# A change to a kernel

A Trainium2 kernel in raw Bass. Each change is traced through the code before it is run; then its result is given, and at the end why.

## The inputs

The reference program's inputs, by name, type and shape:

~~~text
x: float32 [8, 256, 256]
ctx_1024: float32 [8, 256, 256]
mask_BxS2_ff1: float32 [8, 256]
g_xattn: float32 [2]
g_ffn: float32 [2]
L0_ffn_Wg: float32 [256, 16]
L0_ffn_bg: float32 [16]
L0_ffn_W1: float32 [16, 256, 1024]
L0_ffn_b1: float32 [16, 1024]
L0_ffn_W2: float32 [16, 1024, 256]
L0_ffn_b2: float32 [16, 256]
L1_xattn_wq: float32 [256, 256]
L1_xattn_wk: float32 [256, 256]
L1_xattn_wv: float32 [256, 256]
L1_xattn_ln_gamma: float32 [256]
L1_xattn_ln_beta: float32 [256]
L1_xattn_dense_w: float32 [256, 256]
L1_xattn_dense_b: float32 [256]
L1_ffn_rn_g: float32 [256]
L1_ffn_rn_b: float32 [256]
L1_ffn_router_w: float32 [8, 256]
L1_ffn_router_b: float32 [8]
L1_ffn_ln_g: float32 [8, 256]
L1_ffn_ln_b: float32 [8, 256]
L1_ffn_w1: float32 [8, 256, 1024]
L1_ffn_b1: float32 [8, 1024]
L1_ffn_w2: float32 [8, 1024, 256]
L1_ffn_b2: float32 [8, 256]
~~~

## The kernel

This version passes the check below. Parts that the changes do not touch are left out, as marked.

~~~python
from contextlib import ExitStack
import numpy as np
import concourse.bass as bass
from concourse import mybir
F32, BF16, I32 = mybir.dt.float32, mybir.dt.bfloat16, mybir.dt.int32
ACT = mybir.ActivationFunctionType
ALU = mybir.AluOpType
AX = mybir.AxisListType
P = 128
B, S, D = 8, 256, 256
NT = B * S // P
H, DH = 16, 16
# ... lines 13 to 45 left out
        if e.engine in TICKS:
# ... lines 47 to 62 left out
def attention(nc, top, a, K):
# ... lines 64 to 66 left out
    with ExitStack() as ctx:
        sb = lambda n, s, d: ctx.enter_context(nc.sbuf_tensor("a_" + n, s, d))
        ps = lambda n, s, d: ctx.enter_context(nc.psum_tensor(n, s, d))
# ... lines 70 to 106 left out
        s_s2, s_e, s_pv, s_oe, s_ot, s_n = (sem(n) for n in ("s_s2", "s_e", "s_pv", "s_oe", "s_ot", "s_n"))
# ... lines 108 to 257 left out
        def _(e):
            def normalise(n):
                wait(e, s_tt, (n - 2).times(1, 1))
                for c in range(2):
                    t = n.tile() + c
                    e.activation(qn[:, n.mod(2), c:c + 1, :], x_sb[:, bass.ds(t, 1), P * n.mod(2):P * n.mod(2) + P],
                                 ACT.Identity, bias=nmr[:, bass.ds(t, 1)], scale=rstd[:, bass.ds(t, 1)]).then_inc(s_qn, 1)
            def evac(m, g):
# ... lines 266 to 268 left out
                e.activation(ot[:], O[:, 0:S], ACT.Copy).then_inc(s_oe, 1)
# ... lines 270 to 274 left out
            def step(n):
                m, u = n - 2, n + 2
                first = n.reg is None and n.c < 0
                if first:
                    if n.c == -1:
                        e.wait_ge(s_nm, 2)
                    normalise(n + 3)
# ... lines 282 to 293 left out
                if n.reg is None and n.c == 0:
                    normalise(n + 3)
# ... lines 296 to 312 left out
                if u.prepared() and not first and not (n.reg is None and n.c == 0):
                    normalise(n + 3)
            e.wait_ge(s_nm, 1)
            e.wait_ge(s_cst, 5)
            normalise(Unit(0))
# ... lines 318 to 392 left out
        def _(e):
# ... lines 394 to 447 left out
            def out_transposes(m, g):
                wait(e, s_oe, m.times(2, g + 1))
# ... lines 450 to 508 left out
def layer_norm_rows(sem, name, x_sb, tmp, twice=False, eps=1e-5, before=None):
# ... lines 510 to 563 left out
    def act_ahead(e, t, out_sb):
        ahead = 6
        for u in range(ahead if t == 0 else 0):
            act(e, u, out_sb)
        if t + ahead < NT:
            act(e, t + ahead, out_sb)
# ... lines 570 to 577 left out
def keep_clock(e, bank, K, n):
    for _ in range(n):
        e.matmul(bank, K["onesb"][:], K["onesb"][:, 0:1].to_broadcast([P, bank.shape[1]]), start=True, stop=True)
# ... lines 581 to 588 left out
def expert_tiles(nc, sem, pre, K, tiles, rows_dram, y_dram, table, func, cols, load, load_small, side=None):
# ... lines 590 to 593 left out
    with ExitStack() as ctx:
        sb = lambda n, s, d: ctx.enter_context(nc.sbuf_tensor(pre + n, s, d))
        ps = lambda n, s, d: ctx.enter_context(nc.psum_tensor(pre + n, s, d))
# ... lines 597 to 746 left out
def top2_tiles(nc, sem, K, table, cols, load, load_small, out, s_gt):
# ... lines 748 to 751 left out
    with ExitStack() as ctx:
        sb = lambda n, s: ctx.enter_context(nc.sbuf_tensor("e1_" + n, s, F32))
        ps = lambda n, s: ctx.enter_context(nc.psum_tensor("e1_" + n, s, F32))
# ... lines 755 to 772 left out
        with nc.Block() as block:
# ... lines 774 to 795 left out
            def _(e):
# ... lines 797 to 823 left out
                keep_clock(e, Y[0][:], K, 12)
# ... lines 825 to 937 left out
def switch_layer(nc, sem, a, K):
    x_sb, gates = K["x"], K["gates"]
    with ExitStack() as ctx:
# ... lines 941 to 947 left out
        with ExitStack() as c2:
# ... lines 949 to 976 left out
            with nc.Block() as block:
# ... lines 978 to 999 left out
                def _(e):
# ... lines 1001 to 1021 left out
                    keep_clock(e, C[:], K, 12)
# ... lines 1023 to 1028 left out
                    keep_clock(e, C[:], K, 12)
# ... lines 1030 to 1093 left out
        self.a, self.K, self.key = a, K, rows
# ... lines 1095 to 1243 left out
        e.wait_ge(self.s_kf, 5 * t + 4)
        e.tensor_scalar(self.key[:, t, :], self.tk[:, r, 0:D], 0.0, EPS_K, ALU.max, ALU.add).then_inc(self.s_kz, 1)
    def vector_head(self, e):
        e.wait_ge(self.s_w, self.n_w)
        e.wait_ge(self.s_kc, 2)
        for t in range(LEAD):
            self.moments(e, t)
    def vector(self, e, n, means):
        if n == 1:
            self.centre(e, means)
        if n + LEAD < NT:
            self.moments(e, n + LEAD)
        if n + LEAD - 1 < NT:
            self.complete(e, n + LEAD - 1)
    def pool(self, e, n):
        if n == 0:
            e.wait_ge(self.s_kr, NT)
            e.memset(self.values[:, :, 0:1], 1.0)
            e.memset(self.values[:, :, VW - 1:VW], 1.0)
        if n < NT:
            t = n
            em = self.ccol[:, t:t + 1]
            e.wait_ge(self.s_kz, t + 1)
            e.wait_ge(self.s_kf, 5 * t + 5)
            e.tensor_scalar(self.key[:, t, :], self.key[:, t, :], em, None, ALU.mult)
            e.tensor_scalar(self.value(t), self.tk[:, t % 2, D:2 * D], em, None, ALU.mult).then_inc(self.s_kd, 1)
EPS_K, EPS_LN = 1e-6, 1e-6
HW = P + HU
ROWS = NT + 4
VW = D + 2
LEAD = 2
Y0_GROUPS = ((0, 2), (2, 6), (6, NT))
VSLOTS = 17
N_COL = NJ + 4
R_B1, R_G, R_B, R_W, R_RG, R_RB, R_END = 0, 64, 80, 96, 112, 114, 116
EPS_Z = 1e-5
def linear_attention(nc, sem, a, K, out):
    x_sb, gates, lin = K["x"], K["gates"], K["lin"]
    wq, wd, db, gam, bet = lin.wq, lin.wd, lin.db, lin.gam, lin.bet
    with ExitStack() as ctx:
        sb = lambda n, s, d=F32: ctx.enter_context(nc.sbuf_tensor("c_" + n, s, d))
        ps = lambda n: ctx.enter_context(nc.psum_tensor("c_" + n, [P, 512], F32))
        y0, s_y0 = lin.y0, lin.s_y0
        headm, mask = sb("headm", [P, HU]), sb("mask", [P, HW])
        bd = sb("bd", [P, B, 2, HW])
        dbt, dbr = sb("dbt", [1, 3, D], BF16), sb("dbr", [1, D])
        xT = sb("xT", [P, 2, 2, P])
        st = sb("st", [P, 4, 2, 6])
        mvx, mvu = sb("mvx", [P, 2, 2]), sb("mvu", [P, 2, 2])
        rs = sb("rs", [P, 2, 1])
        qh = sb("qh", [P, 2, D])
        qT, qr = sb("qT", [P, 2, 2, P]), sb("qr", [P, 2, 2, P])
        zr = sb("zr", [P, 2, 2, HU])
        att, mixed = sb("att", [P, 4, D]), sb("mixed", [P, 4, D])
        aT = sb("aT", [P, 2, 2, P])
        dn = sb("dn", [P, 2, D])
        st2, mv2, rs2 = sb("st2", [P, 2, 6]), sb("mv2", [P, 2, 2]), sb("rs2", [P, 2, 1])
        eps = sb("eps", [P, 3])
        top = K["top"]
        raw, colT, rb = sb("raw", [R_END, P]), sb("colT", [P, R_END]), sb("rb", [P, E1])
        onesq, wr, wb = sb("onesq", [P, P]), sb("wr", [P, 2, E1]), sb("wb", [P, 2, E1])
        rbw = sb("rbw", [P, E1])
        std, mvd, rd = sb("std", [P, NT, 6]), sb("mvd", [P, NT, 2]), sb("rd", [P, NT, 1])
        z, zT = K["z"], sb("zT", [P, 4, 2, P])
        flat = nc.dram_tensor("c_flat", [B, H, S, DH], F32, kind="Internal").ap()
        TX, QT, OT, AT = (ps(n) for n in ("TX", "QT", "OT", "AT"))
        params = AT[:, 0:R_END]
        AT = AT[:, 0:2 * HW].rearrange("p (h w) -> p h w", h=2)
        UB, DNB = ([ps(f"{n}{i}") for i in range(2)] for n in ("U", "DN"))
        U, DN = ([v[:, 0:D] for v in ring] for ring in (UB, DNB))
        banks = DNB
        ZT, LG = [TX[:, 0:D], UB[1][:, 0:D]], UB[0][:, 0:NT * E1].rearrange("p (t e) -> p t e", e=E1)
        s_raw, s_cl, s_wr, s_rbm, s_rb = (sem("c_" + n) for n in ("raw", "cl", "wr", "rbm", "rbw"))
        s_ds, s_rz, s_zi, s_zz, s_zt, s_ze, s_lg, s_lge = (
            sem("c_" + n) for n in ("ds", "rz", "zi", "zz", "zt", "ze", "lg", "lge"))
        s_fl = [sem(f"c_fl{i}") for i in range(2)]
        s_mi = [sem(f"c_mi{i}") for i in range(4)]
        s_vq, s_sq, s_s2 = sem("c_vq"), sem("c_sq"), sem("c_s2")
        (s_cst, s_gb, s_db, s_kv, s_bd, s_ad, s_tx, s_xe, s_u, s_bn, s_rc, s_ap, s_qt, s_qe, s_rl, s_at, s_z, s_an, s_ot, s_oe,
         s_dd, s_d2, s_r2, s_dn, s_gm, s_x2) = (sem("c_" + n) for n in (
# ... lines 1324 to 1332 stand in the diff
                half = lambda n: a["L1_ffn_" + n].rearrange("e (k i) -> (e k) i", i=P)
                line = lambda n: a["L1_ffn_" + n].rearrange("(k i) -> k i", i=P)
                e.dma_start(raw[R_B1:R_G, :], a["L1_ffn_b1"].rearrange("e (j i) -> (e j) i", i=P)).then_inc(s_raw, 16)
                e.dma_start(raw[R_G:R_B, :], half("ln_g")).then_inc(s_raw, 16)
                e.dma_start(raw[R_B:R_W, :], half("ln_b")).then_inc(s_raw, 16)
                e.dma_start(raw[R_W:R_RG, :], half("router_w")).then_inc(s_raw, 16)
                e.dma_start(raw[R_RG:R_RB, :], line("rn_g")).then_inc(s_raw, 16)
                e.dma_start(raw[R_RB:R_END, :], line("rn_b")).then_inc(s_raw, 16)
                e.dma_start(rb[:], a["L1_ffn_router_b"].rearrange("(o n) -> o n", o=1).to_broadcast([P, E1])).then_inc(s_raw, 16)
                for b in range(B):
                    for t in (2 * b, 2 * b + 1):
                        e.wait_ge(s_an, t + 1)
                        e.dma_start(flat[b, :, P * (t % 2):P * (t % 2) + P, :].rearrange("h n d -> n h d"),
                                    att[:, t % 4, :].rearrange("p (h d) -> p h d", d=DH)).then_inc(s_fl[b % 2], 16)
                    e.wait_ge(s_fl[b % 2], 32 * (b // 2 + 1))
                    for t in (2 * b, 2 * b + 1):
                        wait(e, s_ot, t - 3)
                        e.dma_start(mixed[:, t % 4, :],
                                    flat[b].rearrange("h (r i) d -> (h r) (i d)", i=DH)[P * (t % 2):P * (t % 2) + P, :]
                                    ).then_inc(s_mi[t % 4], 16)
                store_rows(e, out.rearrange("b s d -> (b s) d"), x_sb, s_x2, K["s_kept"])
                store_rows(e, K["rows"], z, s_zz, K["s_kept"])
            @block.gpsimd
            def _(e):
                c = Chain(e, s_cst)
                c(e.memset(headm[:], 1.0))
                c(e.affine_select(out=headm[:], in_=headm[:], compare_op=ALU.is_ge, fill=0.0, base=0,
                                  pattern=[[-DH, HU]], channel_multiplier=1))
                c(e.affine_select(out=headm[:], in_=headm[:], compare_op=ALU.is_ge, fill=0.0, base=DH - 1,
                                  pattern=[[DH, HU]], channel_multiplier=-1))
                c(e.tensor_copy(mask[:, 0:P].rearrange("p (h d) -> p h d", d=DH),
                                headm[:].unsqueeze(2).to_broadcast([P, HU, DH])))
                c(e.tensor_copy(mask[:, P:HW], headm[:]))
                c(e.memset(eps[:, 0:1], EPS_LN * 1e-5))
                c(e.memset(eps[:, 1:2], EPS_LN))
                c(e.memset(eps[:, 2:3], EPS_Z * EPS_Z))
                c(e.memset(onesq[:], 1.0))
                assert c.count == 9
                d = Chain(e, s_db)
                d(e.tensor_copy(dbt[:, 0, :], db[:]))
                d(e.tensor_tensor(dbr[:], db[:], dbt[:, 0, :], ALU.subtract))
                d(e.tensor_copy(dbt[:, 1, :], dbr[:]))
                d(e.tensor_tensor(dbt[:, 2, :], dbr[:], dbt[:, 1, :], ALU.subtract))
                assert d.count == 4
                e.wait_ge(s_gb, 2)
                def rectified(t):
                    r = t % 2
                    e.wait_ge(s_qe, t + 1)
                    wait(e, s_at, t - 1)
                    e.tensor_scalar(qr[:, r], qT[:, r], 0.0, EPS_K, ALU.max, ALU.add).then_inc(s_rl, 1)
                def scaled(t):
                    r = t % 2
                    e.wait_ge(s_dn, t + 1)
                    e.tensor_tensor(dn[:, r], dn[:, r], gam[:], ALU.mult).then_inc(s_gm, 1)
                    e.wait_ge(s_gm, 2 * t + 1)
                    e.tensor_tensor(dn[:, r], dn[:, r], bet[:], ALU.add).then_inc(s_gm, 1)
                def columns():
                    e.wait_ge(s_cl, 2)
                    for dst, r0, n in ((0, R_B1, NJ), (NJ, R_G, 2), (NJ + 2, R_B, 2)):
                        e.tensor_copy(top["par"][:, :, dst:dst + n], colT[:, r0:r0 + n * E1].rearrange("p (e n) -> p e n", n=n))
                    for k in range(2):
                        for dst, r0 in ((wr, R_RG), (wb, R_RB)):
                            i = e.tensor_scalar(dst[:, k, :], colT[:, R_W + k:R_RG:2], colT[:, r0 + k:r0 + k + 1], None, ALU.mult)
                    i.then_inc(s_wr, 1)
                for i in range(END):
                    if i == 4:
                        columns()
                    if 0 <= i - 3 < NT:
                        rectified(i - 3)
                    if 0 <= i - LAG - 1 < NT:
                        scaled(i - LAG - 1)
            @block.tensor
            def _(e):
                def key_values(b):
                    wait(e, s_bd, 2 * (b - 1))
                    for h in range(2):
                        for c in range(2):
                            t = 2 * b + c
                            i = e.matmul(banks[b % 2][:, 0:P + 1] if h == 0 else banks[b % 2][:, D:D + P + 1],
                                         lin.key[:, t, P * h:P * h + P],
                                         lin.values[:, lin.slot(t), (P + 1) * h:(P + 1) * h + P + 1],
                                         start=(c == 0), stop=(c == 1))
                    i.then_inc(s_kv, 1)
                def turn_x(t):
                    e.wait_ge(s_ad, t + 1)
                    wait(e, s_xe, t)
                    for k in range(2):
                        i = e.transpose(TX[:, P * k:P * k + P], x_sb[:, t, P * k:P * k + P], K["identf"][:])
                    i.then_inc(s_tx, 1)
                def queries(t):
                    e.wait_ge(s_xe, t + 1)
                    wait(e, s_ap, t - 1)
                    for k in range(2):
                        i = e.matmul(U[t % 2], xT[:, t % 2, k, :], wq[:, k, :], start=(k == 0), stop=(k == 1))
                    i.then_inc(s_u, 1)
                def turn_q(t):
                    e.wait_ge(s_ap, t + 1)
                    wait(e, s_qe, t)
                    for h in range(2):
                        i = e.transpose(QT[:, P * h:P * h + P], qh[:, t % 2, P * h:P * h + P], K["identf"][:])
                    i.then_inc(s_qt, 1)
                def attend(t):
                    e.wait_ge(s_rl, t + 1)
                    e.wait_ge(s_bd, 2 * (t // 2 + 1))
                    e.wait_ge(s_cl, 2)
                    wait(e, s_an, t)
                    for h in range(2):
                        i = e.matmul(AT[:, h, :], qr[:, t % 2, h, :], bd[:, t // 2, h, :], start=True, stop=True)
                    i.then_inc(s_at, 1)
                def turn_out(t):
                    e.wait_ge(s_mi[t % 4], 16 * (t // 4 + 1))
                    wait(e, s_oe, t)
# ... lines 1445 to 1454 stand in the diff
                    for j in range(3):
                        i = e.matmul(DN[t % 2], K["onesb"][0:1, :], dbt[0:1, j, :], start=False, stop=(j == 2))
                    i.then_inc(s_dd, 1)
                def turn_params():
                    e.wait_ge(s_raw, 16 * 7)
                    e.transpose(params, raw[:], K["identf"][0:R_END, 0:R_END]).then_inc(s_cl, 1)
                def router_bias():
                    e.wait_ge(s_wr, 1)
                    e.wait_ge(s_cst, 9)
                    e.wait_ge(s_bd, 2 * (B - 1))
                    for k in range(2):
                        i = e.matmul(DNB[0][:, 0:E1], onesq[:], wb[:, k, :], start=(k == 0), stop=(k == 1))
                    i.then_inc(s_rbm, 1)
                def turn_z(t):
                    e.wait_ge(s_zz, t + 1)
                    wait(e, s_ze, t - 1)
                    for k in range(2):
                        i = e.transpose(ZT[t % 2][:, P * k:P * k + P], z[:, t, P * k:P * k + P], K["identf"][:])
                    i.then_inc(s_zt, 1)
                def logits(t):
                    e.wait_ge(s_ze, t + 1)
                    for k in range(2):
                        i = e.matmul(LG[:, t, :], zT[:, t % 4, k, :], wr[:, k, :], start=(k == 0), stop=(k == 1))
# ... lines 1478 to 1487 stand in the diff
                        attend(i - 4)
                    if 0 <= i - LAG < NT:
                        turn_out(i - LAG)
                    if 0 <= i - 3 < NT:
                        turn_q(i - 3)
                    if 0 <= i - 1 < NT:
                        queries(i - 1)
                    if i == 2:
                        turn_params()
                    if i == 8:
                        router_bias()
                    if i + 1 < B:
                        key_values(i + 1)
                    for t in tiles_at(i - 2):
                        logits(t)
                    for t in tiles_at(i - 1):
                        turn_z(t)
            @block.scalar
            def _(e):
                e.wait_ge(s_cst, 9)
                def move_x(t):
                    e.wait_ge(s_tx, t + 1)
                    wait(e, s_u, t - 1)
                    e.activation(xT[:, t % 2].rearrange("p k t -> p (k t)"), TX[:, 0:D], ACT.Copy).then_inc(s_xe, 1)
                def apply(t):
                    e.wait_ge(s_rc, t + 1)
                    wait(e, s_qt, t - 1)
                    e.activation(qh[:, t % 2, :], U[t % 2], ACT.Copy, scale=rs[:, t % 2]).then_inc(s_ap, 1)
                def move_q(t):
                    e.wait_ge(s_qt, t + 1)
                    wait(e, s_rl, t - 1)
                    for h in range(2):
                        i = e.activation(qT[:, t % 2, h, :], QT[:, P * h:P * h + P], ACT.Identity,
                                         bias=lin.ccol[:, NT + 2 + h:NT + 3 + h], scale=lin.ccol[:, NT + h:NT + h + 1])
                    i.then_inc(s_qe, 1)
                def root(t):
                    e.wait_ge(s_vq, t + 1)
                    e.activation(rs[:, t % 2], rs[:, t % 2], ACT.Sqrt, bias=eps[:, 0:1]).then_inc(s_sq, 1)
                def root_out(t):
                    e.wait_ge(s_d2, 2 * t + 2)
                    e.activation(rs2[:, t % 2], mv2[:, t % 2, 1:2], ACT.Sqrt, bias=eps[:, 1:2]).then_inc(s_s2, 1)
                def move_out(t):
                    e.wait_ge(s_ot, t + 1)
                    wait(e, s_dd, t - 1)
                    e.activation(aT[:, t % 2].rearrange("p k t -> p (k t)"), OT[:, 0:D], ACT.Copy).then_inc(s_oe, 1)
                def apply_out(t):
                    e.wait_ge(s_r2, t + 1)
                    wait(e, s_x2, t - 1)
                    e.activation(dn[:, t % 2, :], DN[t % 2], ACT.Copy, scale=rs2[:, t % 2]).then_inc(s_dn, 1)
                def root_z(t):
                    e.wait_ge(s_ds, 2 * t + 2)
                    e.activation(rd[:, t], mvd[:, t, 1:2], ACT.Sqrt, bias=eps[:, 2:3], scale=1.0 + EPS_Z).then_inc(s_rz, 1)
                def move_z(t):
                    e.wait_ge(s_zt, t + 1)
                    wait(e, s_lg, t - 3)
                    e.activation(zT[:, t % 4].rearrange("p k t -> p (k t)"), ZT[t % 2], ACT.Copy).then_inc(s_ze, 1)
                for i in range(END):
                    if 0 <= i - 1 < NT:
                        move_x(i - 1)
                    if 0 <= i - LAG - 1 < NT:
                        root_out(i - LAG - 1)
                    if 0 <= i - 2 < NT:
                        root(i - 2)
                    if 0 <= i - LAG < NT:
                        move_out(i - LAG)
                    if 0 <= i - 2 < NT:
                        apply(i - 2)
                    if 0 <= i - 3 < NT:
                        move_q(i - 3)
                    if 0 <= i - LAG - 1 < NT:
                        apply_out(i - LAG - 1)
                    if i == 2:
                        e.wait_ge(s_cl, 1)
                        e.activation(colT[:], params, ACT.Copy).then_inc(s_cl, 1)
                    for t in tiles_at(i - 1):
                        move_z(t)
                    for t in tiles_at(i):
                        root_z(t)
            @block.vector
            def _(e):
                def block_diagonal(b):
                    e.wait_ge(s_kv, b + 1)
                    for h in range(2):
                        v, z = ((banks[b % 2][:, 1:P + 1], banks[b % 2][:, 0:1]) if h == 0 else
                                (banks[b % 2][:, D:D + P], banks[b % 2][:, D + P:D + P + 1]))
                        e.tensor_tensor(bd[:, b, h, 0:P], v, mask[:, 0:P], ALU.mult)
                        e.tensor_scalar(bd[:, b, h, P:HW], mask[:, P:HW], z, None, ALU.mult).then_inc(s_bd, 1)
                def add_expert(t):
                    for (t0, t1), s in zip(Y0_GROUPS, s_y0):
                        if t == t0:
                            e.wait_ge(s, 16)
                    e.scalar_tensor_tensor(x_sb[:, t, :], y0[:, t, :], K["gk0"][:, t:t + 1], x_sb[:, t, :], ALU.mult, ALU.add
                                           ).then_inc(s_ad, 1)
                def measure_x(t):
                    e.wait_ge(s_ad, t + 1)
                    e.bn_stats(st[:, t % 4, 0, :], x_sb[:, t, :]).then_inc(s_bn, 1)
                def measure(t):
                    r = t % 2
                    e.wait_ge(s_u, t + 1)
                    e.bn_stats(st[:, t % 4, 1, :], U[r]).then_inc(s_bn, 1)
                    first = 4 * t + 1 + min(2, NT - t)
                    e.wait_ge(s_bn, first - 1)
                    e.bn_aggr(mvx[:, r, :], st[:, t % 4, 0, :]).then_inc(s_bn, 1)
                    e.wait_ge(s_bn, first)
                    e.bn_aggr(mvu[:, r, :], st[:, t % 4, 1, :]).then_inc(s_bn, 1)
                    e.wait_ge(s_bn, first + 2)
                    wait(e, s_ap, t - 1)
                    e.scalar_tensor_tensor(rs[:, r], mvx[:, r, 1:2], EPS_LN, mvu[:, r, 1:2], ALU.mult, ALU.add).then_inc(s_vq, 1)
                def inverse(t):
                    e.wait_ge(s_sq, t + 1)
                    e.reciprocal(rs[:, t % 2], rs[:, t % 2]).then_inc(s_rc, 1)
                def inverse_out(t):
                    e.wait_ge(s_s2, t + 1)
                    e.reciprocal(rs2[:, t % 2], rs2[:, t % 2]).then_inc(s_r2, 1)
                def divide(t):
                    r = t % 2
                    e.wait_ge(s_at, t + 1)
                    if t >= 4:
                        e.wait_ge(s_fl[(t // 2) % 2], 32 * (t // 4))
                    e.tensor_scalar(zr[:, r], AT[:, :, P:HW], EPS_K, None, ALU.add).then_inc(s_z, 1)
                    e.wait_ge(s_z, 2 * t + 1)
                    e.reciprocal(zr[:, r], zr[:, r]).then_inc(s_z, 1)
                    e.wait_ge(s_z, 2 * t + 2)
                    e.tensor_tensor(att[:, t % 4, :].rearrange("p (h g d) -> p h g d", h=2, d=DH),
                                    AT[:, :, 0:P].rearrange("p h (g d) -> p h g d", d=DH),
                                    zr[:, r].unsqueeze(3).to_broadcast([P, 2, HU, DH]), ALU.mult).then_inc(s_an, 1)
                def measure_out(t):
                    e.wait_ge(s_dd, t + 1)
                    e.bn_stats(st2[:, t % 2, :], DN[t % 2]).then_inc(s_d2, 1)
                    e.wait_ge(s_d2, 2 * t + 1)
                    e.bn_aggr(mv2[:, t % 2, :], st2[:, t % 2, :]).then_inc(s_d2, 1)
                def finish(t):
                    e.wait_ge(s_gm, 2 * t + 2)
                    e.tensor_tensor(x_sb[:, t, :], x_sb[:, t, :], dn[:, t % 2, :], ALU.add).then_inc(s_x2, 1)
                for w in (gam, bet):
                    e.tensor_scalar(w[:], w[:], gates[:, 3:4], None, ALU.mult).then_inc(s_gb, 1)
                def measure_z(t):
                    e.wait_ge(s_x2, t + 1)
                    e.bn_stats(std[:, t, :], x_sb[:, t, :]).then_inc(s_ds, 1)
                    e.wait_ge(s_ds, 2 * t + 1)
                    e.bn_aggr(mvd[:, t, :], std[:, t, :]).then_inc(s_ds, 1)
                def normalise(t):
                    e.wait_ge(s_rz, t + 1)
                    e.reciprocal(rd[:, t], rd[:, t]).then_inc(s_zi, 1)
                    e.wait_ge(s_zi, t + 1)
                    e.tensor_scalar(z[:, t, :], x_sb[:, t, :], mvd[:, t, 0:1], rd[:, t], ALU.subtract, ALU.mult).then_inc(s_zz, 1)
                e.wait_ge(s_cst, 5)
                for i in range(END):
# ... lines 1636 to 1642 stand in the diff
                        add_expert(i)
                    if i < NT:
                        measure_x(i)
                    if i < B:
                        block_diagonal(i)
                    if 0 <= i - 2 < NT:
                        inverse(i - 2)
                    if 0 <= i - LAG - 1 < NT:
                        inverse_out(i - LAG - 1)
                    if 0 <= i - 4 < NT:
                        divide(i - 4)
                    if 0 <= i - LAG - 2 < NT:
                        finish(i - LAG - 2)
                    if i == 8:
                        e.wait_ge(s_raw, 16 * 7)
                        e.wait_ge(s_rbm, 1)
# ... lines 1659 to 1664 stand in the diff
                e.wait_ge(s_lge, 1)
def top2_layer(nc, sem, a, K, out):
    x_sb, gates = K["x"], K["gates"]
    par, lg = K["top"]["par"], K["top"]["lg"]
    with ExitStack() as ctx:
        sb = lambda n, s, d=F32: ctx.enter_context(nc.sbuf_tensor("d_" + n, s, d))
        table = sb("table", [P, SLOTS, 3], I32)
        etab = sb("etab", [P, 2, SLOTS], I32)
        gT = sb("gT", [2 * NT, P])
        s_rt, s_et = sem("d_rt"), sem("d_et")
        s_od, s_gc, s_gt = sem("d_od"), sem("d_gc"), sem("d_gt")
        s_sd = [sem("d_scaled_act"), sem("d_scaled_pool")]
        def entry(e, n, k, top):
            return e.value_load(etab[0:1, k, bass.ds(n.times(1), 1)], min_val=0, max_val=top)
        def load(e, n, second, dst, s, free):
            x, new = entry(e, n, 0, E1 - 1), entry(e, n, 1, 1)
            if second:
                src = a["L1_ffn_w2"].rearrange("e (j p) d -> p (e j) d", p=P)[:, bass.ds(x * NJ, NJ), :]
            else:
                src = a["L1_ffn_w1"].rearrange("e (k p) f -> p (e k) f", p=P)[:, bass.ds(x * 2, 2), :]
            free()
            e.dma_start(dst, src, **({} if n.reg is None and n.c < 2 else {"cond": new})).then_inc(s, 16)
        def load_small(e, n, col, s_col, b2, s_b2):
            x = entry(e, n, 0, E1 - 1)
            e.dma_start(col, par[:, bass.ds(x, 1), :]).then_inc(s_col, 16)
            e.dma_start(b2, a["L1_ffn_b2"][bass.ds(x, 1), :].to_broadcast([P, D])).then_inc(s_b2, 16)
        with ExitStack() as c2:
            sb2 = lambda n, s, d=F32: c2.enter_context(nc.sbuf_tensor("d_" + n, s, d))
            ps2 = lambda n, s, d=F32: c2.enter_context(nc.psum_tensor("d_" + n, s, d))
            w, iw, cb = (sb2(n, [P, NT, E1]) for n in ("w", "iw", "cb"))
            ohs, w2 = sb2("ohs", [P, 2, NT, E1]), sb2("w2", [P, 2, NT, E1])
            oh = [ohs[:, i] for i in range(2)]
            both = sb2("both", [P, NT, E1], BF16)
            asum = sb2("asum", [P, E1], BF16)
            t1 = sb2("t1", [P, 12, NT])
            gcat = sb2("gcat", [P, 2, NT])
            t8 = sb2("t8", [P, 6, E1])
            i8 = sb2("i8", [P, 2, E1], I32)
            HALF = (SLOTS + 1) // 2
            sf = sb2("sf", [P, 2 * HALF, E1])
            sg = sb2("sg", [P, SLOTS, E1])
            es = sb2("es", [P, 2, SLOTS])
            place = sb2("place", [P, P])
            part, ttile = sb2("part", [P, NT]), [sb2(f"ttile{i}", [P, NT]) for i in range(2)]
            si, sj = sb2("si", [P, 2, NT], I32), sb2("sj", [P, 2, NT], I32)
            s1, stl, spos = (sb2(n, [P, 2, NT]) for n in ("s1", "stl", "spos"))
            ohp = [sb2(f"ohp{i}", [P, NT, P], BF16) for i in range(2)]
            rhs = [sb2(f"rhs{i}", [P, NT, 3, SLOTS], BF16) for i in range(2)]
            lf = sb2("lf", [P, 2, SLOTS])
            li = sb2("li", [P, SLOTS], I32)
            F, L, C, G = (ps2(n, [P, 512]) for n in ("F", "L", "C", "G"))
            Cv = C[:, 0:NT * E1].rearrange("p (t e) -> p t e", e=E1)
            s_cn, s_ex, s_r2, s_io = (sem("d_" + n) for n in ("cn", "ex", "r2", "io"))
            N_IO = 6
            AT_BOTH, AT_DIFF, AT_GATES = 14, 15, 2
            with nc.Block() as block:
                @block.sync
                def _(e):
                    e.wait_ge(s_et, 1)
                    for n in range(2):
                        load(e, Unit(n), 0, K["w1"][:, n], K["s_w1"][n], lambda: None)
                        load(e, Unit(n), 1, K["w2"][:, n], K["s_w2"][n], lambda: None)
                    e.wait_ge(s_gc, 2)
                    e.dma_start(K["gate2"].rearrange("(o p) d -> o (p d)", p=P), gT[:]).then_inc(s_gt, 16)
                    e.wait_ge(K["s_kept"], 32 * (NT // GT))
                @block.gpsimd
                def _(e):
                    e.iota(iw[:], pattern=[[0, NT], [-1, E1]], base=E1, channel_multiplier=0,
                           allow_small_or_imprecise_dtypes=True).then_inc(s_io, 1)
                    number_rows(e, place, part, ttile[0], 0, s_io)
                    e.iota(ttile[1][:], pattern=[[1, NT]], base=NT, channel_multiplier=0,
                           allow_small_or_imprecise_dtypes=True).then_inc(s_io, 1)
                    e.iota(sf[:], pattern=[[1, HALF], [HALF, 2], [0, E1]], base=0, channel_multiplier=0,
                           allow_small_or_imprecise_dtypes=True).then_inc(s_io, 1)
                    for k in range(2):
                        e.wait_ge(s_rt, k + 1)
                        list_scaled(e, rhs[k], None, ttile[k][:], s_sd[1])
                @block.tensor
                def _(e):
                    keep_clock(e, C[:], K, 20)
# ... lines 1745 to 1747 left out
                    keep_clock(e, F[:], K, 20)
# ... lines 1749 to 1756 left out
                    keep_clock(e, F[:], K, 12)
# ... lines 1758 to 1850 left out
        K = {"x": sb("x_sb", [P, NT + 2, D], F32), "ctx": sb("ctx_sb", [P, NT + 2, D], F32),
             "gates": sb("gates", [P, 8], F32)}
# ... lines 1853 to 1902 left out
~~~

## The check

Each version is built for the chip and then run in the instruction-level simulator with its race detector on. The run must end, and the outputs must be finite and agree with the reference within bounds. A version can fail by a data race, a semaphore race, a deadlock, NaN or inf, wrong values, a read of memory that it has not written, or a refusal by the build. The simulator fills memory that was never written with NaN and refuses most reads of bytes that still belong to an earlier tile.

## Change 1, to the kernel above

~~~diff
--- before.py
+++ after.py
@@ -1324,9 +1324,9 @@
              "cst", "gb", "dbt", "kv", "bd", "ad", "tx", "xe", "u", "bn", "rc", "ap", "qt", "qe", "rl", "at", "z", "an", "ot", "oe",
              "dd", "d2", "r2", "dn", "gm", "x2"))
         LAG = 8
-        END = NT + LAG + 5
+        END = NT + LAG + 4
         def tiles_at(i):
-            return [t for t in range(NT) if max(t + LAG + 3, NT + 1 + t // 2) == i]
+            return [t for t in range(NT) if max(t + LAG + 2, NT + 1 + t // 2) == i]
         with nc.Block() as block:
             @block.sync
             def _(e):
@@ -1445,10 +1445,11 @@
                     for h in range(2):
                         i = e.transpose(OT[:, P * h:P * h + P], mixed[:, t % 4, P * h:P * h + P], K["identf"][:])
                     i.then_inc(s_ot, 1)
-                def dense(t):
-                    e.wait_ge(s_oe, t + 1)
+                def dense(t, ahead):
                     wait(e, s_dn, t - 1)
                     e.wait_ge(s_rb, 1)
+                    keep_clock(e, DNB[t % 2][:], K, ahead)
+                    e.wait_ge(s_oe, t + 1)
                     e.wait_ge(s_bd, 2 * B)
                     for k in range(2):
                         e.matmul(DN[t % 2], aT[:, t % 2, k, :], wd[:, k, :], start=(k == 0), stop=False)
@@ -1478,10 +1479,10 @@
                     i.then_inc(s_lg, 1)
                 key_values(0)
                 for i in range(END):
-                    if i >= NT + LAG:
-                        keep_clock(e, QT[:], K, 2)
+                    if i > NT + LAG:
+                        keep_clock(e, QT[:], K, 4)
                     if 0 <= i - LAG - 1 < NT:
-                        dense(i - LAG - 1)
+                        dense(i - LAG - 1, 0 if i < NT else 4 if i < NT + 2 else 2)
                     if 0 <= i - 1 < NT:
                         turn_x(i - 1)
                     if 0 <= i - 4 < NT:
@@ -1636,7 +1637,8 @@
                     if 0 <= i - LAG - 1 < NT:
                         measure_out(i - LAG - 1)
                     for t in tiles_at(i - 1):
-                        normalise(t)
+                        if t < NT - 2:
+                            normalise(t)
                     if 0 <= i - 2 < NT:
                         measure(i - 2)
                     if i < NT:
@@ -1659,6 +1661,8 @@
                         e.tensor_tensor(rbw[:], DNB[0][:, 0:E1], rb[:], ALU.add).then_inc(s_rb, 1)
                     for t in tiles_at(i):
                         measure_z(t)
+                        if t >= NT - 2:
+                            normalise(t)
                 e.wait_ge(s_lg, NT)
                 e.wait_ge(s_rb, 1)
                 e.tensor_tensor(top["lg"][:], LG, rbw[:].unsqueeze(1).to_broadcast([P, NT, E1]), ALU.add).then_inc(s_lge, 1)
~~~

### Trace

1. Hunks in order.
 - `END` falls from `NT + LAG + 5` = 29 to 28. `tiles_at` uses `t + LAG + 2` instead of `t + LAG + 3`. This shifts measure_z, root_z, normalise, turn_z, move_z and logits.
 - `dense(t, ahead)` adds `keep_clock` on the whole bank `DNB[t % 2]`, after the `s_dn` and `s_rb` waits. The `s_oe` wait moves behind it, while the `s_bd` wait stays behind it.
 - The tensor loop's QT `keep_clock` starts at i = 25 instead of 24, with 4 matmuls instead of 2. `ahead` is 0 for i < 16, 4 for i = 16 and 17, then 2.
 - On the vector queue, `normalise` for t = 14 and 15 leaves the start of the next iteration and follows its own `measure_z`.

2. The schedule, with NT = 16 and LAG = 8, is max(t + 10, 17 + t//2). Tiles 0,1 fall at 17; 2,3 at 18; 4,5 at 19; 6,7 at 20; 8,9 at 21; 10,11 at 22; 12,13 at 23; 14 at 24; 15 at 25. Formerly 13, 14 and 15 were at 24, 25 and 26, and the rest are unchanged. The furthest consumer is `logits` at `tiles_at(i - 2)`, so tile 15 is at i = 27. `range(28)` ends at 27, so `s_lg` reaches 16 and `e.wait_ge(s_lg, NT)` is met. gpsimd's last work is `scaled(15)` at i = 24. No call is dropped by the shorter loop.

3. Does `measure_z` now come before the `finish` it waits for on its own queue? `finish(i - 10)` stands earlier in the body. Tile 13 has finish and measure_z both at i = 23, tile 14 both at 24, and tile 15 both at 25. `e.wait_ge(s_x2, t + 1)` therefore waits for an instruction already issued. A shift of one more would have hung. This closes with no iteration to spare.

4. Does each normalise run exactly once and in order? Tiles 12 and 13 run at i = 24 from `tiles_at(23)`. Tile 14 runs at the end of i = 24, and at i = 25 the first loop sees it and skips it. Tile 15 runs at the end of i = 25 and is skipped at 26. The order is 0 to 15, so `e.wait_ge(s_zi, t + 1)` and the `s_zz` counts keep their meaning.

5. Can the inline normalise form a cycle? Vector i = 24 ends on `e.wait_ge(s_rz, 15)`, which needs scalar `root_z(14)` at the end of scalar i = 24. Scalar first passes these:
 - `root_out(15)`: `s_d2` 32, from `measure_out(15)` at the start of vector i = 24.
 - `apply_out(15)`: `s_r2` 16, from `inverse_out(15)` in vector i = 24, before the block; and `s_x2` 14, from finish(13) at 23.
 - `move_z(12)` and `move_z(13)`: `s_zt` 13 and 14, `s_lg` 9 and 10.

 The transposes for 12 and 13 are in tensor i = 24. They wait `s_zz` 13 and 14 from vector normalise(12) and (13), which precede the blocking wait, and `s_ze` 11 and 12 from scalar i = 23. `s_lg` 10 comes from logits(9) at tensor i = 23.
 Tensor i = 24 first runs `dense(15)`: `s_dn` 14 from apply_out(13) at scalar 22, and `s_oe` 16 from move_out(15) at scalar 23. Then logits(10) and (11) need `s_ze` 11 and 12. All are earlier. `root_z(14)` itself needs `s_ds` 30, already issued by measure_z(14). No cycle.

6. The same for i = 25. Vector finish(15) needs `s_gm` 32 from gpsimd i = 24, which needs `s_dn` 16 from scalar i = 24. It then issues measure_z(15) and waits `s_rz` 16. Scalar i = 25 runs move_z(14), needing `s_zt` 15 and `s_lg` 11, then root_z(15). Tensor i = 25 runs the QT fill, logits(12) and (13) on `s_ze` 13 and 14 from scalar 24, and turn_z(14) on `s_zz` 15 from the end of vector 24 and `s_ze` 13. None waits on normalise(15). At tensor 26, logits(14) needs `s_ze` 15 and turn_z(15) needs `s_zz` 16. Scalar 26 then does move_z(15), and tensor 27 logits(15) on `s_ze` 16. It drains.

7. Same-engine hazards around the inline normalise: `rd[:, 14]` is written by scalar and reached through `s_rz`. `mvd[:, 14, 0:1]` is written by `bn_aggr` on the vector queue and read there soon after. The Trainium skill's VectorE page warns that its DRAIN does not protect a same-engine read-after-write. Here scalar's root_z waited on `s_ds` 30, bn_aggr's completion, before it raised `s_rz` to 15, which vector waits on. `rd` between reciprocal and tensor_scalar is guarded by `s_zi`. `x_sb[:, 14]` is guarded by the `s_x2` wait in measure_z. All ordered.

8. Are the rings still safe with 12 and 13 paired? turn_z(13) rewrites `UB[1]` after `s_ze` 12, which means move_z(11) finished reading. turn_z(14) rewrites TX after `s_ze` 13, and turn_z(15) waits for 14. The four-deep `zT` is held by `wait(e, s_lg, t - 3)`: move_z(15) writes slot 3 after `s_lg` 12, so after logits(11). These waits are by count and do not depend on the iteration.

9. The fill in `DNB[t % 2]` spans 512 columns, more than `DN`'s 256. Who else reads that bank?
 - `apply_out(t - 2)` reads DN: `wait(e, s_dn, t - 1)` stands before the fill.
 - `measure_out(t - 2)`'s bn_stats: it precedes `s_d2`, `s_s2`, `s_r2` and so the same apply_out, covered transitively.
 - The router bias in `DNB[0][:, 0:E1]` is read into `rbw`: `e.wait_ge(s_rb, 1)` stands before the fill.
 - `block_diagonal` reads columns up to D + 128, and the `s_bd` wait now stands after the fill. The suspicion is an overwrite of key-value sums. Real fills start at i = 16, t = 7. dense(0) at i = 9 on the same queue already passed `e.wait_ge(s_bd, 2 * B)`, and `ahead` is 0 for t = 0 to 6. Closed by `0 if i < NT`.

10. After the fill, does dense accumulate on ones? Its first real matmul has `start=(k == 0)`, which on the skill's PSUM page clears the written-bits of the bank and overwrites. The later four add over the same 256 columns. The fill's remains beyond D are never read again, since key_values ended at i = 6. Tensor writes land in issue order by the same page. While the fill writes one DN bank, vector or scalar may read the other, which is a separate bank.

11. Operands: `DNB[t % 2][:]` is [P, 512] fp32, one bank of 2 KiB. The moving operand is 512 columns of bf16 `onesb`, the same form as the fill on `QT[:]`. `aT` is read only after `s_oe` t + 1, which still precedes the real matmuls. Delaying that wait past the fill exposes nothing, since the fill reads only `onesb`.

12. QT fill from i = 25: the last reader is move_q(15). attend(15) at tensor i = 19 waited `s_rl` 16, which gpsimd raises only after `s_qe` 16. The read has ended before any fill. More matmuls change only time.

13. Weighing: the riskiest new access is the full-bank fill in `DNB` ahead of the `s_bd` wait. It is closed by dense(0)'s earlier `e.wait_ge(s_bd, 2 * B)` on the same queue, with `s_dn` and `s_rb` ahead of the fill. The tight inline normalise has no cycle, and no count is lost. The forecast is a pass.

Verdict before the run: it passes the check (chance of passing: 95 in 100).

### Result

The version passed the check. It also gave the right result on a Trainium2 chip.

## Why change 1 passed

A near version failed with a data race:

~~~text
PsumBankConflict: PSUM bank conflict (core 0): Activation READ(c_TX) and the earlier PE WRITE(c_TX) both use PSUM bank 0, partitions 0-31, and nothing orders them: the earlier instruction is PE instruction #2297 and engine Activation is only synchronized with PE instructions through #2293.
Prior Instruction I-5554 :  PE Matmult out=[dt.float32@c_TX_set+256:[[512, 128], [1, 256]]] in=[dt.bfloat16@onesb_set:[[128, 128], [0, 256]], dt.bfloat16@onesb_set:[[128, 128], [1, 128]]] start_tensor_calc=True stop_tensor_calc=True tile_size=(128, 128) tile_position=(0, 0) 
[cut]
~~~

From that version to this one:

~~~diff
--- before.py
+++ after.py
@@ -1446,8 +1446,9 @@
                         i = e.transpose(OT[:, P * h:P * h + P], mixed[:, t % 4, P * h:P * h + P], K["identf"][:])
                     i.then_inc(s_ot, 1)
-                def dense(t):
-                    e.wait_ge(s_oe, t + 1)
+                def dense(t, ahead):
                     wait(e, s_dn, t - 1)
                     e.wait_ge(s_rb, 1)
+                    keep_clock(e, DNB[t % 2][:], K, ahead)
+                    e.wait_ge(s_oe, t + 1)
                     e.wait_ge(s_bd, 2 * B)
                     for k in range(2):
@@ -1479,8 +1480,8 @@
                 key_values(0)
                 for i in range(END):
-                    if i >= NT:
-                        keep_clock(e, TX[:, D:2 * D], K, 4 if i < NT + 2 or i >= NT + LAG else 2)
+                    if i > NT + LAG:
+                        keep_clock(e, QT[:], K, 4)
                     if 0 <= i - LAG - 1 < NT:
-                        dense(i - LAG - 1)
+                        dense(i - LAG - 1, 0 if i < NT else 4 if i < NT + 2 else 2)
                     if 0 <= i - 1 < NT:
                         turn_x(i - 1)
~~~

The easiest break was a clock-keeping fill written into a PSUM bank that another engine still reads. In the near version, `keep_clock(e, TX[:, D:2 * D], K, ...)` ran from `i >= NT` with no wait before it. Its columns are disjoint from `TX[:, 0:D]`, but the bank is the same. The message reports exactly that: an Activation read of `c_TX` against a PE write at `c_TX_set+256`, unordered after #2293.

The message does not name the iteration. The first pair that no wait orders is `move_z(0)` against the two fills at i = 19, so that is the likely one. If #2293 is the last transpose of `turn_z(0)` and waits are not counted, the two transposes of `turn_z(1)` and the two fills reach #2297. `move_z(14)` against the four fills at i = 26 would give the same distance, but it comes later.

The passing version's fills leave TX alone. In `dense`, `wait(e, s_dn, t - 1)` and `e.wait_ge(s_rb, 1)` precede `keep_clock(e, DNB[t % 2][:], K, ahead)`, so `apply_out(t - 2)` and the `rbw` read are finished. `ahead` is 0 until i = 16, long after `dense(0)` passed `e.wait_ge(s_bd, 2 * B)`. The QT fill starts at i = 25, after `attend(15)` at i = 19 waited for `s_rl` 16, which follows `move_q(15)`.

The rule, in the message and on the PSUM skill page, is that ordering goes by bank and partition quadrant, not by column.

The shorter schedule also holds: `finish(t)` precedes `measure_z(t)` in the vector body.

The trace in hindsight. Steps 9 and 12 decided it: every reader of the filled DN and QT banks was followed to a wait ahead of the fill. Steps 3, 5 and 6 rightly closed the earlier measurement and the inline `normalise`; the counts 30, 14, 12 and the 28 iterations recompute as stated. The simulator pass settles the doubts about a cycle and about bank order for this build, and the reported chip run gave the right result. Step 8's ring counts agree too. The body of `wait` is left out; steps 8 and 9 read it as waiting for the count given, which its uses support.

To carry over. When filler matmuls are added or moved, list every engine that still reads any column of the target PSUM bank, and find the wait on the tensor queue before the filler that covers each one.
